# A change to a kernel

A Trainium2 kernel in raw Bass. Each change is traced through the code before it is run; then its result is given, and at the end why.

## The inputs

From the reference program:

~~~python
kernel_name = 'mk_adj_resnorm_d4_adj_r2_a3e782'
~~~

The reference program's inputs, by name, type and shape:

~~~text
x: float32 [64, 128, 128]
adj: float32 [128, 128]
L0_gnn_W1: float32 [256, 128]
L0_gnn_b1: float32 [256]
L0_gnn_g1: float32 [256]
L0_gnn_be1: float32 [256]
L0_gnn_W2: float32 [128, 256]
L0_gnn_b2: float32 [128]
L0_gnn_g2: float32 [128]
L0_gnn_be2: float32 [128]
L1_gnn_W1: float32 [128, 128]
L1_gnn_b1: float32 [128]
L1_gnn_W2: float32 [128, 128]
L1_gnn_b2: float32 [128]
L2_gnn_W_lin: float32 [128, 128]
L2_gnn_W_val: float32 [128, 128]
L2_gnn_a: float32 [4, 32]
L2_gnn_W_out: float32 [128, 128]
L2_gnn_src: int32 [256]
L2_gnn_dst: int32 [256]
L3_gnn_Wg0: float32 [128, 128]
L3_gnn_bg0: float32 [128]
L3_gnn_Wg1: float32 [128, 128]
L3_gnn_bg1: float32 [128]
L3_gnn_Wih: float32 [4, 512, 128]
L3_gnn_Whh: float32 [4, 512, 128]
L3_gnn_bih: float32 [4, 512]
L3_gnn_bhh: float32 [4, 512]
~~~

## The kernel

This version passes the check below. Parts that the changes do not touch are left out, as marked.

~~~python
from contextlib import ExitStack
import numpy as np
import concourse.bass as bass
from concourse import mybir
from concourse.alu_op_type import AluOpType as ALU
FP = mybir.dt.float32
ACT = mybir.ActivationFunctionType
AX = mybir.AxisListType
B, N, D = 64, 128, 128
HID = 256
E = 256
HEADS = 4
DH = D // HEADS
SKIPS = 4
TPG = 4
GW = TPG * D
G = B // TPG
NC0 = HID // 128
EPS = 1e-5
SLOPE = 0.2
COLS = ["b1a", "b1b", "g1a", "g1b", "be1a", "be1b", "b2", "g2", "be2", "l1b1", "l1b2", "bg0", "bg1", "att"]
COL = {name: k for k, name in enumerate(COLS)}
BIH = len(COLS)
BHH = BIH + 4 * SKIPS
NCOL = BHH + 4 * SKIPS
MATS = ["w1a", "w1b", "w2a", "w2b", "l1w1", "l1w2", "wlin", "wval", "wout", "wg0", "wg1"]
MAT = {name: k * 128 for k, name in enumerate(MATS)}
PROBES = 15
PASSES = 4
MID = N // 2
ROUNDS = 1
CUT = 16
DEFLATE = 2.0 * np.sqrt(2.0) / (8.0 * 2.0 ** -24)
TINY = 1e-30
FAR = 1e30
SMALL, HUGE = 1e-15, 1e15
FIRST = 8
SECOND = FIRST + 3 * G + 3
TURN = SECOND + 2 * G + 2
assert TURN + G + 2 < N - 2
EARLY = slice(0, B * 3 // 4)
LATE = slice(B * 3 // 4, B)
TAIL = 2
UNIT_B = {1: 4, 2: 8, 3: 8, 4: 16}
GATE_FN = [ACT.Sigmoid, ACT.Sigmoid, ACT.Tanh, ACT.Sigmoid]
def steps(eng, step, lag):
    head = lag + 2 + lag % 2
    for s in range(head):
        step(s, s % 2)
    with eng.Fori(head, G - 1, 2) as s:
        step(s, 0)
        step(s + 1, 1)
    for s in range(G, G + lag):
        step(s, s % 2)
def at(s, n):
    return isinstance(s, int) and s == n
def on(s, lag):
    return not isinstance(s, int) or 0 <= s - lag < G
def since(g, n):
    return not isinstance(g, int) or g >= n
def build(nc, x, adj, adj_t, cols, mats, wih, whh, edges, out):
    ctx = ExitStack()
    with ctx:
        def sb(name, *shape, dt=FP):
            return ctx.enter_context(nc.sbuf_tensor(name, [N, *shape], dt))
        def sem(name):
            return ctx.enter_context(nc.semaphore(name))
        bank = [ctx.enter_context(nc.psum_tensor(f"bank{k}", [128, 512], FP)) for k in range(8)]
        X = sb("X", B * D)
        H = sb("H", NC0 * B * N)
        V2 = H[:, 0:B * D]
        HT = H[:, B * D:2 * B * D]
        OT = sb("OT", B * N)
# ... lines 74 to 77 left out
        wih_sb = sb("wih_sb", SKIPS, 4 * D)
        whh_sb = sb("whh_sb", SKIPS, 4 * D)
# ... lines 80 to 91 left out
        A = sb("A", N)
        QT = sb("QT", N)
        VB = sb("VB", N)
        VV = [VB, sb("VC", N)]
        WW = sb("WW", N)
        rowb = sb("rowb", N)
        WB = sb("WB", N)
# ... lines 99 to 112 left out
        Z = sb("Z", N)
        gam = sb("gam", N)
        sg = sb("sg", 96)
        ZT = sb("ZT", N)
        U = sb("U", N)
        UT = sb("UT", N)
# ... lines 119 to 123 left out
        stx = sb("stx", B, 6)
        mean = sb("mean", B)
        rstd = sb("rstd", B)
        shift = gam[:, 0:B]
        lnt = sb("lnt", 4, B)
# ... lines 129 to 146 left out
        le, pr, scf, scb = [OT[:, k * 2 * E:(k + 1) * 2 * E].rearrange("p (c e) -> p c e", c=2) for k in range(4)]
        logit, attn = [OT[:, k * 2 * E:(k + 1) * 2 * E].rearrange("p (c e) -> p c e", c=2) for k in (4, 5)]
        bsum = sb("bsum", 4 * SKIPS)
        gate = [OT[:, h * 4 * GW:(h + 1) * 4 * GW].rearrange("p (g c) -> p g c", g=4) for h in range(2)]
        cell = [OT[:, (8 + h) * GW:(9 + h) * GW] for h in range(2)]
        tcel = [OT[:, (10 + h) * GW:(11 + h) * GW] for h in range(2)]
        hprev = [OT[:, (12 + h) * GW:(13 + h) * GW] for h in range(2)]
        fc = [OT[:, (14 + h) * GW:(15 + h) * GW] for h in range(2)]
# ... lines 155 to 166 left out
        s_act, s_acta = sem("act_done"), sem("act_asked")
        def stage_sems(prefix, names):
            return {n: sem(f"{prefix}_{n}") for n in names.split()}
        a0 = stage_sems("l0a", "agg agg_copied hid hid_copied")
# ... lines 171 to 173 left out
        g2 = stage_sems("l2a", "normed fed tr tr_copied proj q_copied v_copied gath gath_copied lrelu logit logit_copied")
        h2 = stage_sems("l2b", "vals weighted agg agg_copied res added")
        k3 = stage_sems("l3a", "normed fed agg agg_copied lin lin_biased lin_relu agg2 agg2_copied lin2 lin2_biased lin2_relu")
        m3 = stage_sems("lstm", "gates ig f gates_read cell tanh_cell h prod")
        o3 = stage_sems("out", "tr added scaled normed last")
        block = ctx.enter_context(nc.Block())
        def tile(t, g, k):
            return t[:, bass.ds(g * GW + k * D, D)]
        def group(t, g):
            return t[:, bass.ds(g * GW, GW)]
        def m(name):
            return mat[:, MAT[name]:MAT[name] + 128]
        def c(name):
            return col[:, COL[name]:COL[name] + 1]
        def sc(j):
            return sm[:, j:j + 1]
        RS, CS, DG, T0, DEG, DEG1, DC, DC1, POS, POS1, _, _, SQ, SQ1, DI, DI1, NT, NT1 = range(18)
        SIG, NRM2, SGN, LIVE, DEN, NEGC, PCOL, KDOT, VCOL, WCOL, NV, NW, TWOS = range(20, 33)
        NCV1, BETA = range(33, 35)
        DEAD = 47
        LO, HI, STEP, LAM, CNT, GAMR, N2, MX, LABS, LMAX, ROWS = range(36, 47)
        LSTM, done = [], 0
        for w in range(1, SKIPS + 1):
            pairs = B // UNIT_B[w] // 2
            LSTM.append((w, UNIT_B[w], pairs, done))
            done += pairs * 2 * w
        def win(w, b0, i):
            n = N // w
            return HT.rearrange("p (b t) -> p b t", t=N)[:, bass.ds(b0, UNIT_B[w]), i:i + (n - 1) * w + 1:w]
        def cut(t, w):
            n = UNIT_B[w] * (N // w)
            return t[:, 0:n].rearrange("p (b v) -> p b v", b=UNIT_B[w])
        @block.sync
        def _(sp):
            sp.dma_start(adj_sb[:, :], adj).then_inc(s_adj, 16)
            sp.dma_start(adjT_sb[:, :], adj_t).then_inc(s_adj, 16)
            sp.dma_start(col[:, :], cols).then_inc(s_mat, 16)
            sp.dma_start(mat[:, :], mats).then_inc(s_mat, 16)
            for k in range(4):
                b0, b1 = k * B // 4, (k + 1) * B // 4
                sp.dma_start(X[:, b0 * D:b1 * D].rearrange("p (b d) -> p b d", d=D),
                             x[b0:b1].rearrange("b n d -> n b d")).then_inc(s_x, 16)
            sp.dma_start(edge_i[:, :], edges).then_inc(s_w, 16)
            sp.dma_start(wih_sb[:, :, :], wih).then_inc(s_w, 16)
            sp.dma_start(whh_sb[:, :, :], whh).then_inc(s_w, 16)
            def store(g, normed, count):
                sp.wait_ge(normed, count)
                sp.dma_start(out[bass.ds(g * TPG, TPG)].rearrange("b n d -> n b d"),
                             group(X, g).rearrange("p (b d) -> p b d", d=D)).then_inc(s_store, 16)
            with sp.Fori(0, G - TAIL) as g:
                store(g, o3["normed"], g + 1)
            for g in range(G - TAIL, G):
                store(g, o3["last"], g - (G - TAIL) + 1)
            sp.wait_ge(s_store, 16 * G)
        @block.gpsimd
        def _(pool):
            gp = nc.gpsimd
            gp.memset(identw[:, :], 0.0).then_inc(s_const, 1)
            gp.memset(ones[:, :], 1.0).then_inc(s_const, 1)
            gp.memset(head_mask[:, :], 1.0).then_inc(s_const, 1)
            pool.wait_ge(s_const, 3)
            gp.affine_select(out=identw[:, :], in_=identw[:, :], compare_op=ALU.not_equal, fill=1.0, base=1,
                             pattern=[[-1, N + 2]], channel_multiplier=1).then_inc(s_const, 1)
            gp.affine_select(out=head_mask[:, :], in_=head_mask[:, :], compare_op=ALU.is_ge, fill=0.0, base=0,
                             pattern=[[-DH, HEADS]], channel_multiplier=1).then_inc(s_const, 1)
            pool.wait_ge(s_const, 5)
            gp.affine_select(out=head_mask[:, :], in_=head_mask[:, :], compare_op=ALU.is_ge, fill=0.0, base=DH - 1,
                             pattern=[[DH, HEADS]], channel_multiplier=-1).then_inc(s_const, 1)
            gp.iota(probe_idx[:, :], pattern=[[1, PROBES]], base=1, channel_multiplier=0,
                    allow_small_or_imprecise_dtypes=True).then_inc(s_const, 1)
            gp.iota(grid_idx[:, :], pattern=[[1, PROBES]], base=1, channel_multiplier=PROBES,
                    allow_small_or_imprecise_dtypes=True).then_inc(s_const, 1)
            gp.iota(part_idx[:, :], pattern=[[0, 1]], base=0, channel_multiplier=1,
                    allow_small_or_imprecise_dtypes=True).then_inc(s_const, 1)
            gp.iota(edge_idx[:, :], pattern=[[1, E]], base=0, channel_multiplier=0,
                    allow_small_or_imprecise_dtypes=True).then_inc(s_const, 1)
            for k in range(N - 2):
                pool.wait_ge(s_sq, k + 2)
                gp.tensor_scalar(lives[:, k + 1:k + 2], sc(SIG), TINY, None, ALU.is_gt)
                gp.tensor_scalar(sc(DEAD), sc(SIG), TINY, FAR, ALU.is_le, ALU.mult).then_inc(s_flag, 1)
        CONSTS = 10
        @block.vector
        def _(dve):
            v = nc.vector
            n = [0]
            pes, sqs, acts = [0], [0], [0]
            def did(ins):
                n[0] += 1
                ins.then_inc(s_vec, 1)
                return n[0]
            def link(ins):
                dve.wait_ge(s_vec, did(ins))
            def from_pe():
                pes[0] += 1
                dve.wait_ge(s_pe, pes[0])
            def from_sqrt():
                sqs[0] += 1
                dve.wait_ge(s_sqr, sqs[0])
            def from_act():
                acts[0] += 1
                dve.wait_ge(s_act, acts[0])
            def absolute(o, i):
                return v.scalar_tensor_tensor(out=o, in0=i, scalar=-1.0, in1=i, op0=ALU.mult, op1=ALU.max)
            def dot(o, a, b, tmp):
                return v.scalar_tensor_tensor(out=tmp, in0=a, scalar=1.0, in1=b, op0=ALU.mult, op1=ALU.mult,
                                              accum_out=o)
            def axpy(o, a, s, b):
                return v.scalar_tensor_tensor(out=o, in0=a, scalar=s, in1=b, op0=ALU.mult, op1=ALU.add)
# ... lines 282 to 308 left out
            v.scalar_tensor_tensor(out=A[:, :], in0=A[:, :], scalar=sc(DI), in1=bank[0][:, 0:N],
                                   op0=ALU.mult, op1=ALU.mult).then_inc(s_row, 1)
            def need(count):
                dve.wait_ge(s_vec, count)
            def finish_norm(Q=slice(0, B)):
                me, mo, qe, qo = stx[:, Q, 1], stx[:, Q, 4], stx[:, Q, 2], stx[:, Q, 5]
                did(v.tensor_tensor(lnt[:, 0, Q], me, mo, ALU.subtract))
                did(v.tensor_tensor(mean[:, Q], me, mo, ALU.add))
                link(v.tensor_tensor(lnt[:, 1, Q], qe, qo, ALU.add))
                did(v.tensor_tensor(lnt[:, 0, Q], lnt[:, 0, Q], lnt[:, 0, Q], ALU.mult))
                did(v.tensor_scalar(mean[:, Q], mean[:, Q], 0.5, None, ALU.mult))
                link(v.tensor_scalar(lnt[:, 1, Q], lnt[:, 1, Q], 1.0 / D, EPS, ALU.mult, ALU.add))
                axpy(lnt[:, 2, Q], lnt[:, 0, Q], 0.25, lnt[:, 1, Q]).then_inc(s_acta, 1)
                from_act()
                link(v.reciprocal(rstd[:, Q], lnt[:, 3, Q]))
            def normalise(g, signal):
                for k in range(TPG):
                    b = g * TPG + k
                    ins = v.tensor_scalar(tile(X, g, k), tile(X, g, k), mean[:, bass.ds(b, 1)],
                                          rstd[:, bass.ds(b, 1)], ALU.subtract, ALU.mult)
                ins.then_inc(signal, 1)
            def finish_batch(stats, k, gamma, beta, width):
                for j, st in enumerate(stats):
                    link(v.bn_aggr(bnp[:, 8 + 2 * j:10 + 2 * j], st))
                mv = bnp[:, 8:8 + 2 * width].rearrange("p (j t) -> p j t", t=2)
                v.tensor_scalar(bnp[:, 12:12 + width], mv[:, :, 1], EPS, None, ALU.add).then_inc(s_acta, 1)
                from_act()
                link(v.reciprocal(bnp[:, 12:12 + width], bnp[:, 14:14 + width]))
                link(v.tensor_tensor(bnp[:, k:k + width], gamma, bnp[:, 12:12 + width], ALU.mult))
                link(v.tensor_tensor(bnp[:, 12:12 + width], mv[:, :, 0], bnp[:, k:k + width], ALU.mult))
                v.tensor_tensor(bnp[:, k + width:k + 2 * width], beta, bnp[:, 12:12 + width],
                                ALU.subtract).then_inc(s_acta, 1)
# ... lines 341 to 368 left out
            def l0_second(k):
                g = k - TURN - 1
                if 0 <= g < G:
                    dve.wait_ge(d0["added"], g + 1)
                    for i in range(TPG):
                        v.bn_stats(stx[:, g * TPG + i, :], X[:, (g * TPG + i) * D:(g * TPG + i + 1) * D])
# ... lines 375 to 641 left out
            def add_and_stats(g, src, ready, signal):
                dve.wait_ge(ready, g + 1)
                v.tensor_tensor(group(X, g), src, group(X, g), ALU.add).then_inc(signal, 1)
                dve.wait_ge(signal, g + 1)
                for k in range(TPG):
                    v.bn_stats(stx[:, bass.ds(g * TPG + k, 1), :], tile(X, g, k))
# ... lines 648 to 705 left out
            link(v.tensor_tensor(scf[:, :, :], scf[:, :, :], scb[:, :, :], ALU.max))
            v.tensor_tensor(le[:, :, :], le[:, :, :], scf[:, :, :], ALU.subtract).then_inc(s_acta, 1)
            from_act()
            for k in range(2):
# ... lines 710 to 739 left out
            steps(dve, step, 2)
            def biased(dst, src, bias):
                return v.tensor_tensor(dst.rearrange("p (b d) -> p b d", d=D), src.rearrange("p (b d) -> p b d", d=D),
                                       bias[:, :].unsqueeze(1).to_broadcast([N, TPG, D]), ALU.add)
            def step(s, par):
# ... lines 745 to 755 left out
                if on(s, 4):
                    g = s - 4
                    dve.wait_ge(k3["lin2"], g + 1)
                    biased(group(HT, g), bank[3][:, :], B1T).then_inc(k3["lin2_biased"], 1)
            steps(dve, step, 4)
            for w, nb, pairs, first in LSTM:
                def body(pair):
                    for i in range(w):
                        for h in range(2):
                            u = pair * 2 * w + first + 2 * i + h
                            gt, ce = cut2(gate[h], w), cut(cell[h], w)
                            dve.wait_ge(m3["ig"], u + 1)
                            if i:
                                c1 = pair * 2 * (w - 1) + prods + 2 * (i - 1) + h + 1
                                v.tensor_tensor(gt[0], gt[0], gt[2], ALU.mult).then_inc(m3["prod"], 1)
                                dve.wait_ge(m3["f"], c1)
                                v.tensor_tensor(cut(fc[h], w), gt[1], ce, ALU.mult).then_inc(m3["prod"], 1)
                                dve.wait_ge(m3["prod"], 2 * c1)
                                v.tensor_tensor(ce, cut(fc[h], w), gt[0], ALU.add).then_inc(m3["cell"], 1)
                            else:
                                v.tensor_tensor(ce, gt[0], gt[2], ALU.mult).then_inc(m3["cell"], 1)
                        for h in range(2):
                            u = pair * 2 * w + first + 2 * i + h
                            gt = cut2(gate[h], w)
                            dve.wait_ge(m3["tanh_cell"], u + 1)
                            dst = cut(hprev[h], w) if i < w - 1 else win(w, (pair * 2 + h) * nb, w - 1)
                            v.tensor_tensor(dst, gt[3], cut(tcel[h], w), ALU.mult).then_inc(m3["h"], 1)
                prods = sum(p * 2 * (x - 1) for x, _, p, _ in LSTM if x < w)
                cut2 = lambda t, w: [cut(t[:, j, :], w) for j in range(4)]
                body(0)
                with dve.Fori(1, pairs) as pair:
                    body(pair)
            for g in range(G):
                w = slice(g * GW, (g + 1) * GW)
                dve.wait_ge(o3["tr"], g + 1)
                v.tensor_tensor(X[:, w], bank[g % 8][:, :], X[:, w], ALU.add).then_inc(o3["added"], 1)
                dve.wait_ge(o3["added"], g + 1)
                for k in range(TPG):
                    b = g * TPG + k
                    last = did(v.bn_stats(stx[:, b, :], X[:, b * D:(b + 1) * D]))
                if g % (G // 4) == G // 4 - 1:
                    need(last)
                    Q = slice((g + 1 - G // 4) * TPG, (g + 1) * TPG)
                    finish_norm(Q)
                    v.scalar_tensor_tensor(out=shift[:, Q], in0=mean[:, Q], scalar=-1.0, in1=rstd[:, Q],
                                           op0=ALU.mult, op1=ALU.mult).then_inc(o3["scaled"], 1)
            for g in range(G - TAIL, G):
                normalise(g, o3["last"])
        @block.scalar
        def _(act):
            a = nc.scalar
            asked = [0]
            def ask():
                asked[0] += 1
                act.wait_ge(s_acta, asked[0])
            act.wait_ge(s_sq, 1)
            a.activation(sm[:, SQ:SQ + 2], sm[:, DC:DC + 2], ACT.Sqrt).then_inc(s_sqr, 1)
            def norm_sqrt(Q=slice(0, B)):
                ask()
                a.activation(lnt[:, 3, Q], lnt[:, 2, Q], ACT.Sqrt).then_inc(s_act, 1)
            def l0_norm(k):
                if k == SECOND - 2:
                    ask()
                    a.activation(bnp[:, 14:16], bnp[:, 12:14], ACT.Sqrt).then_inc(s_act, 1)
                    ask()
                if k == TURN - 1:
                    ask()
                    a.activation(bnp[:, 14:15], bnp[:, 12:13], ACT.Sqrt).then_inc(s_act, 1)
                    ask()
                if k == TURN + G + 2:
                    norm_sqrt()
            def l0(k):
                s = k - FIRST - 1
                if 0 <= s < 3 * G:
# ... lines 830 to 835 left out
                    else:
                        act.wait_ge(a0["hid"], 2 * g + j + 1)
                        a.activation(H[:, g * GW + j * B * N:g * GW + j * B * N + GW], bank[4 + j][:, :], ACT.Identity,
                                     bias=col[:, COL["b1a"] + j:COL["b1a"] + j + 1]).then_inc(a0["hid_copied"], 1)
                s = k - SECOND + 2
                if 0 <= s < 2 * G:
# ... lines 842 to 852 left out
                if 0 <= g < G:
                    if g >= 2:
                        act.wait_ge(d0["tr"], g - 1)
                    a.activation(buf[0][g % 2][:, :], OT[:, g * GW:(g + 1) * GW], ACT.Identity, scale=bnp[:, 4:5],
                                 bias=bnp[:, 5:6]).then_inc(d0["affine"], 1)
            for k in range(N - 1):
                act.wait_ge(s_sq, k + 2)
                a.activation(sc(TWOS), sc(NRM2), ACT.Sqrt, scale=4.0).then_inc(s_sqr, 1)
                if k < N - 2:
                    act.wait_ge(s_spread, k + 1)
# ... lines 863 to 869 left out
            ask()
            a.activation(log_adj[:, :], log_adj[:, :], ACT.Ln).then_inc(s_act, 1)
            def feed_group(g, par, sems, used):
                act.wait_ge(sems["normed"], g + 1)
                if since(g, 2):
                    act.wait_ge(sems[used], g - 1)
                a.activation(feed[par][:, :], group(X, g), ACT.Copy).then_inc(sems["fed"], 1)
# ... lines 877 to 896 left out
            def step(s, par):
                if on(s, 1):
                    g = s - 1
                    q = (par - 1) % 2
                    act.wait_ge(g2["tr"], g + 1)
                    if since(g, 2):
                        act.wait_ge(g2["proj"], g - 1)
                    a.activation(buf[0][q][:, :], bank[0][:, :], ACT.Copy).then_inc(g2["tr_copied"], 1)
                if on(s, 2):
                    g = s - 2
                    act.wait_ge(g2["proj"], g + 1)
                    a.activation(group(V2, g), bank[2][:, :], ACT.Copy).then_inc(g2["v_copied"], 1)
                if on(s, 0):
                    feed_group(s, par, g2, "tr")
# ... lines 911 to 922 left out
            ask()
            a.activation(pr[:, :, :], le[:, :, :], ACT.Exp).then_inc(s_act, 1)
            def step(s, par):
                if at(s, G):
                    norm_sqrt(EARLY)
                if on(s, 1):
                    g = s - 1
                    q = (par - 1) % 2
                    act.wait_ge(h2["agg"], g + 1)
                    if since(g, 2):
                        act.wait_ge(h2["res"], g - 1)
                    a.activation(buf[0][q][:, :], bank[2][:, :], ACT.Copy).then_inc(h2["agg_copied"], 1)
            steps(act, step, 2)
            def step(s, par):
# ... lines 937 to 958 left out
                if on(s, 4):
                    g = s - 4
                    act.wait_ge(k3["lin2_biased"], g + 1)
                    a.activation(group(HT, g), group(HT, g), ACT.Relu).then_inc(k3["lin2_relu"], 1)
            steps(act, step, 4)
            for w, nb, pairs, first in LSTM:
                def body(pair, fresh):
                    for i in range(w):
                        for h in range(2):
                            u = pair * 2 * w + first + 2 * i + h
                            act.wait_ge(m3["gates"], u + 1)
                            if not (fresh and i == 0 and w == 1):
                                act.wait_ge(m3["h"], u - 1)
                            for j in (0, 2, 3) if i == 0 else (0, 2, 1, 3):
                                ins = a.activation(cut(gate[h][:, j, :], w), cut(bank[4 * h + j], w), GATE_FN[j],
                                                   bias=bsum[:, 4 * (w - 1) + j:4 * (w - 1) + j + 1])
                                if j == 2:
                                    ins.then_inc(m3["ig"], 1)
                                if j == 1:
                                    ins.then_inc(m3["f"], 1)
                            ins.then_inc(m3["gates_read"], 1)
                        for h in range(2):
                            u = pair * 2 * w + first + 2 * i + h
                            act.wait_ge(m3["cell"], u + 1)
                            a.activation(cut(tcel[h], w), cut(cell[h], w), ACT.Tanh).then_inc(m3["tanh_cell"], 1)
                body(0, True)
                with act.Fori(1, pairs) as pair:
                    body(pair, False)
            for q in range(4):
                Q = slice(q * B // 4, (q + 1) * B // 4)
                ask()
                a.activation(lnt[:, 3, Q], lnt[:, 2, Q], ACT.Sqrt).then_inc(s_act, 1)
                act.wait_ge(o3["scaled"], q + 1)
                for g in range(q * G // 4, min((q + 1) * G // 4, G - TAIL)):
                    for b in range(g * TPG, (g + 1) * TPG):
                        ins = a.activation(X[:, b * D:(b + 1) * D], X[:, b * D:(b + 1) * D], ACT.Identity,
                                           scale=rstd[:, b:b + 1], bias=shift[:, b:b + 1])
                    ins.then_inc(o3["normed"], 1)
        @block.tensor
        def _(pe):
            t = nc.tensor
            asked = [0]
            def ask():
                asked[0] += 1
                pe.wait_ge(s_ask, asked[0])
            def spread(dst, column, sel):
                return t.matmul(dst, column.to_broadcast([N, N]), sel, start=True, stop=True)
            def turn(dst, src):
                return t.transpose(dst, src, ident)
            def row_to_col(dst, rows):
                return t.transpose(dst, rows[0:1, :], ident[0:1, 0:1])
            def turn_col(dst, column):
                return t.transpose(dst, column.to_broadcast([N, N]), ident)
            ask()
            turn_col(bank[0][:, 0:N], sc(DI))
            turn_col(bank[0][:, N:2 * N], sc(DI1)).then_inc(s_pe, 1)
            def l0(k, half):
                w = slice(half * GW // 2, (half + 1) * GW // 2)
                s = k - FIRST
# ... lines 1018 to 1050 left out
                if 0 <= g < G:
                    if half == 0:
                        pe.wait_ge(d0["affine"], g + 1)
                        if g >= 2:
                            pe.wait_ge(d0["added"], g - 1)
                    done = d0["tr"]
                    for i in (2 * half, 2 * half + 1):
                        ins = turn(bank[3 + g % 2][:, i * N:(i + 1) * N], buf[0][g % 2][:, i * N:(i + 1) * N])
                if half == 1 and done is not None:
                    ins.then_inc(done, 1)
            pe.wait_ge(s_row, 1)
            spread(bank[0][:, 1:N], identw[:, 1:2], A[:, 1:N]).then_inc(s_pe, 1)
            pe.wait_ge(s_xrow, 1)
            row_to_col(bank[1][:, 0:1], VV[0]).then_inc(s_xturn, 1)
            for k in range(N - 2):
                J = slice(k + 1, N)
# ... lines 1067 to 1210 left out
            def step(s, par):
# ... lines 1212 to 1231 left out
                if on(s, 2):
                    g = s - 2
                    pe.wait_ge(h2["agg_copied"], g + 1)
                    if since(g, 1):
                        pe.wait_ge(h2["added"], g)
                    for k in range(TPG):
                        ins = t.matmul(bank[4][:, k * D:(k + 1) * D], buf[0][par][:, k * N:(k + 1) * N], m("wout"),
# ... lines 1239 to 1241 left out
            def step(s, par):
# ... lines 1243 to 1271 left out
                if on(s, 4):
                    g = s - 4
                    pe.wait_ge(k3["agg2_copied"], g + 1)
                    if since(g, 1):
                        pe.wait_ge(k3["lin2_biased"], g)
                    t.matmul(bank[3][:, :], m("wg1"), buf[2][par][:, :], start=True, stop=True
                             ).then_inc(k3["lin2"], 1)
            steps(pe, step, 4)
            pe.wait_ge(k3["lin2_relu"], G)
            for w, nb, pairs, first in LSTM:
                def body(pair, fresh):
                    for i in range(w):
                        for h in range(2):
                            u = pair * 2 * w + first + 2 * i + h
                            if not (fresh and i == 0 and w == 1):
                                pe.wait_ge(m3["gates_read"], u - 1)
                            if i == 0 and fresh and w > 1:
                                pe.wait_ge(m3["h"], first - 2 * (w - 1))
                            elif i == 0 and w > 1:
                                pe.wait_ge(m3["h"], first)
                            js = (0, 2, 3) if i == 0 else (0, 2, 1, 3)
                            for j in js:
                                ins = t.matmul(cut(bank[4 * h + j], w), wih_sb[:, w - 1, j * D:(j + 1) * D],
                                               win(w, (pair * 2 + h) * nb, i), start=True, stop=(i == 0))
                            if i:
                                pe.wait_ge(m3["h"], u - 1)
                                for j in js:
                                    ins = t.matmul(cut(bank[4 * h + j], w), whh_sb[:, w - 1, j * D:(j + 1) * D],
                                                   cut(hprev[h], w), start=False, stop=True)
                            ins.then_inc(m3["gates"], 1)
                body(0, True)
                with pe.Fori(1, pairs) as pair:
                    body(pair, False)
            pe.wait_ge(m3["gates_read"], done - 1)
            pe.wait_ge(m3["h"], done - 2 * SKIPS)
            for g in range(G):
                if g == 4:
                    pe.wait_ge(m3["gates_read"], done)
                if g == G // 2:
                    pe.wait_ge(m3["h"], done)
                if g >= 8:
                    pe.wait_ge(o3["added"], g - 7)
                for k in range(TPG):
                    b = g * TPG + k
                    ins = turn(bank[g % 8][:, k * N:(k + 1) * N], HT[:, b * N:(b + 1) * N])
                ins.then_inc(o3["tr"], 1)
def kernel(**inputs):
    import numpy as _np
    import concourse.bacc as _bacc
    from concourse import mybir as _mybir
    from concourse.bass_utils import run_bass_kernel_spmd as _run
    nc = _bacc.Bacc("TRN2", target_bir_lowering=False, num_devices=1)
    arrays = layout(**inputs)
    args = {k: nc.dram_tensor(k, a.shape, _mybir.dt.from_np(a.dtype), kind="ExternalInput").ap()
            for k, a in arrays.items()}
    out = nc.dram_tensor("out", (B, N, D), _mybir.dt.float32, kind="ExternalOutput").ap()
    build(nc, **args, out=out)
    r = _run(nc, [arrays], core_ids=[0])
    return r.results[0]["out"]
# ... lines 1331 to 1352 left out
~~~

## The check

Each version is built for the chip and then run in the instruction-level simulator with its race detector on. The run must end, and the outputs must be finite and agree with the reference within bounds. A version can fail by a data race, a semaphore race, a deadlock, NaN or inf, wrong values, a read of memory that it has not written, or a refusal by the build. The simulator fills memory that was never written with NaN and refuses most reads of bytes that still belong to an earlier tile. The race detector takes semaphore waits and drains, with what follows from them, as order. Queue order serves between TensorE's matmuls and transposes, except in the row-tile case below; on another engine it does not order a compute instruction's write after an earlier compute instruction's read, whatever the distance. It also counts as data races, when nothing orders them, two engines on one PSUM bank and 32-partition quadrant, reads included; two matmuls from different row tiles of one tiling mode into one bank and quadrant; and two Pool instructions in which different Q7 cores both read or both write the same 16 partitions, the cores being counted from each operand's start partition. A wait on an engine's compute instruction covers its earlier compute instructions. Most reads of SBUF or PSUM bytes last written under another tensor's name are refused, padding included.

## Change 1, to the kernel above

~~~diff
--- before.py
+++ after.py
@@ -40,8 +40,9 @@
 assert TURN + G + 2 < N - 2
 EARLY = slice(0, B * 3 // 4)
 LATE = slice(B * 3 // 4, B)
-TAIL = 2
-UNIT_B = {1: 4, 2: 8, 3: 8, 4: 16}
+UNIT_B = {1: 4, 2: 8, 3: 8, 4: 8}
+BLOCK = 2 * UNIT_B[4] // TPG
+UNIT_PAIRS = B // UNIT_B[4] // 2
 GATE_FN = [ACT.Sigmoid, ACT.Sigmoid, ACT.Tanh, ACT.Sigmoid]
 def steps(eng, step, lag):
     head = lag + 2 + lag % 2
@@ -147,6 +148,9 @@
         le, pr, scf, scb = [OT[:, k * 2 * E:(k + 1) * 2 * E].rearrange("p (c e) -> p c e", c=2) for k in range(4)]
         logit, attn = [OT[:, k * 2 * E:(k + 1) * 2 * E].rearrange("p (c e) -> p c e", c=2) for k in (4, 5)]
         bsum = sb("bsum", 4 * SKIPS)
+        xs = {w: [[V2[:, (w - 3) * 2048 + (h * w + i) * UNIT_B[w] * (N // w):][:, 0:UNIT_B[w] * (N // w)]
+                   for i in range(w)] for h in range(2)] for w in (3, 4)}
+        half = sb("half", 2 * UNIT_B[4])
         gate = [OT[:, h * 4 * GW:(h + 1) * 4 * GW].rearrange("p (g c) -> p g c", g=4) for h in range(2)]
         cell = [OT[:, (8 + h) * GW:(9 + h) * GW] for h in range(2)]
         tcel = [OT[:, (10 + h) * GW:(11 + h) * GW] for h in range(2)]
@@ -174,8 +178,8 @@
         g2 = stage_sems("l2a", "normed fed tr tr_copied proj q_copied v_copied gath gath_copied lrelu logit logit_copied")
         h2 = stage_sems("l2b", "vals weighted agg agg_copied res added")
         k3 = stage_sems("l3a", "normed fed agg agg_copied lin lin_biased lin_relu agg2 agg2_copied lin2 lin2_biased lin2_relu")
-        m3 = stage_sems("lstm", "gates ig f gates_read cell tanh_cell h prod")
-        o3 = stage_sems("out", "tr added scaled normed last")
+        m3 = stage_sems("lstm", "gates ig f gates_read cell tanh_cell h prod xs")
+        o3 = stage_sems("out", "tr added stats rstd rstd_step normed_pool normed_act normed_dve")
         block = ctx.enter_context(nc.Block())
         def tile(t, g, k):
             return t[:, bass.ds(g * GW + k * D, D)]
@@ -200,6 +204,16 @@
         def win(w, b0, i):
             n = N // w
             return HT.rearrange("p (b t) -> p b t", t=N)[:, bass.ds(b0, UNIT_B[w]), i:i + (n - 1) * w + 1:w]
+        def gate_bank(w, h, j):
+            if w < SKIPS:
+                return bank[4 * (1 - h) + j][:, :]
+            return bank[4 + 2 * h + j // 2][:, j % 2 * 256:(j % 2 + 1) * 256]
+        def gates_of(i):
+            return (0, 2, 3) if i == 0 else (0, 2, 1, 3)
+        def unit(w, pair, i, h):
+            return next(f for x, _, _, f in LSTM if x == w) + pair * 2 * w + 2 * i + h
+        def copies(w, pair, i, h):
+            return (0 if w == 3 else 24) + pair * 2 * w + 2 * i + h
         def cut(t, w):
             n = UNIT_B[w] * (N // w)
             return t[:, 0:n].rearrange("p (b v) -> p b v", b=UNIT_B[w])
@@ -216,14 +230,22 @@
             sp.dma_start(edge_i[:, :], edges).then_inc(s_w, 16)
             sp.dma_start(wih_sb[:, :, :], wih).then_inc(s_w, 16)
             sp.dma_start(whh_sb[:, :, :], whh).then_inc(s_w, 16)
-            def store(g, normed, count):
-                sp.wait_ge(normed, count)
+            def store(g):
                 sp.dma_start(out[bass.ds(g * TPG, TPG)].rearrange("b n d -> n b d"),
                              group(X, g).rearrange("p (b d) -> p b d", d=D)).then_inc(s_store, 16)
-            with sp.Fori(0, G - TAIL) as g:
-                store(g, o3["normed"], g + 1)
-            for g in range(G - TAIL, G):
-                store(g, o3["last"], g - (G - TAIL) + 1)
+            for g in range(G - BLOCK):
+                sp.wait_ge(o3["normed_pool"], (g + 1) * TPG)
+                store(g)
+            sp.wait_ge(o3["normed_act"], TPG)
+            store(G - 4)
+            sp.wait_ge(o3["normed_dve"], TPG)
+            store(G - 3)
+            sp.wait_ge(o3["normed_pool"], (G - BLOCK + 1) * TPG)
+            store(G - 2)
+            sp.wait_ge(o3["normed_act"], TPG + 2)
+            sp.wait_ge(o3["normed_dve"], TPG + 1)
+            sp.wait_ge(o3["normed_pool"], (G - BLOCK + 1) * TPG + 1)
+            store(G - 1)
             sp.wait_ge(s_store, 16 * G)
         @block.gpsimd
         def _(pool):
@@ -251,6 +273,44 @@
                 pool.wait_ge(s_sq, k + 2)
                 gp.tensor_scalar(lives[:, k + 1:k + 2], sc(SIG), TINY, None, ALU.is_gt)
                 gp.tensor_scalar(sc(DEAD), sc(SIG), TINY, FAR, ALU.is_le, ALU.mult).then_inc(s_flag, 1)
+            gp.memset(half[:, :], -0.5).then_inc(o3["rstd_step"], 1)
+            done_steps = [1]
+            def link(ins):
+                done_steps[0] += 1
+                ins.then_inc(o3["rstd_step"], 1)
+                pool.wait_ge(o3["rstd_step"], done_steps[0])
+            def normalise(b):
+                gp.tensor_scalar(X[:, b * D:(b + 1) * D], X[:, b * D:(b + 1) * D], mean[:, b:b + 1], rstd[:, b:b + 1],
+                                 ALU.subtract, ALU.mult).then_inc(o3["normed_pool"], 1)
+            for p in range(UNIT_PAIRS):
+                nb = 2 * UNIT_B[4]
+                Q = slice(p * nb, (p + 1) * nb)
+                me, mo, qe, qo = stx[:, Q, 1], stx[:, Q, 4], stx[:, Q, 2], stx[:, Q, 5]
+                pool.wait_ge(o3["stats"], (p + 1) * BLOCK)
+                gp.tensor_tensor(lnt[:, 0, Q], me, mo, ALU.subtract).then_inc(o3["rstd_step"], 1)
+                gp.tensor_tensor(mean[:, Q], me, mo, ALU.add).then_inc(o3["rstd_step"], 1)
+                done_steps[0] += 2
+                link(gp.tensor_tensor(lnt[:, 1, Q], qe, qo, ALU.add))
+                gp.tensor_tensor(lnt[:, 0, Q], lnt[:, 0, Q], lnt[:, 0, Q], ALU.mult).then_inc(o3["rstd_step"], 1)
+                gp.tensor_scalar(mean[:, Q], mean[:, Q], 0.5, None, ALU.mult).then_inc(o3["rstd_step"], 1)
+                done_steps[0] += 2
+                link(gp.tensor_scalar(lnt[:, 1, Q], lnt[:, 1, Q], 1.0 / D, EPS, ALU.mult, ALU.add))
+                link(gp.tensor_scalar(lnt[:, 0, Q], lnt[:, 0, Q], 0.25, None, ALU.mult))
+                link(gp.tensor_tensor(lnt[:, 2, Q], lnt[:, 0, Q], lnt[:, 1, Q], ALU.add))
+                link(gp.tensor_tensor(rstd[:, Q], lnt[:, 2, Q], half[:, :], ALU.pow))
+                link(gp.tensor_tensor(lnt[:, 0, Q], rstd[:, Q], rstd[:, Q], ALU.mult))
+                link(gp.tensor_tensor(lnt[:, 0, Q], lnt[:, 0, Q], lnt[:, 2, Q], ALU.mult))
+                link(gp.tensor_scalar(lnt[:, 0, Q], lnt[:, 0, Q], -0.5, 1.5, ALU.mult, ALU.add))
+                gp.tensor_tensor(rstd[:, Q], rstd[:, Q], lnt[:, 0, Q], ALU.mult).then_inc(o3["rstd"], 1)
+                if p < UNIT_PAIRS - 1:
+                    pool.wait_ge(o3["rstd"], p + 1)
+                    for b in range(p * nb, (p + 1) * nb):
+                        normalise(b)
+                else:
+                    link(gp.tensor_scalar(shift[:, Q], mean[:, Q], -1.0, None, ALU.mult))
+                    gp.tensor_tensor(shift[:, Q], shift[:, Q], rstd[:, Q], ALU.mult).then_inc(o3["rstd"], 1)
+                    for b in [(G - 2) * TPG + k for k in range(TPG)] + [B - 1]:
+                        normalise(b)
         CONSTS = 10
         @block.vector
         def _(dve):
@@ -758,49 +818,92 @@
                     dve.wait_ge(k3["lin2"], g + 1)
                     biased(group(HT, g), bank[3][:, :], B1T).then_inc(k3["lin2_biased"], 1)
             steps(dve, step, 4)
-            for w, nb, pairs, first in LSTM:
-                def body(pair):
-                    for i in range(w):
-                        for h in range(2):
-                            u = pair * 2 * w + first + 2 * i + h
-                            gt, ce = cut2(gate[h], w), cut(cell[h], w)
-                            dve.wait_ge(m3["ig"], u + 1)
-                            if i:
-                                c1 = pair * 2 * (w - 1) + prods + 2 * (i - 1) + h + 1
-                                v.tensor_tensor(gt[0], gt[0], gt[2], ALU.mult).then_inc(m3["prod"], 1)
-                                dve.wait_ge(m3["f"], c1)
-                                v.tensor_tensor(cut(fc[h], w), gt[1], ce, ALU.mult).then_inc(m3["prod"], 1)
-                                dve.wait_ge(m3["prod"], 2 * c1)
-                                v.tensor_tensor(ce, cut(fc[h], w), gt[0], ALU.add).then_inc(m3["cell"], 1)
-                            else:
-                                v.tensor_tensor(ce, gt[0], gt[2], ALU.mult).then_inc(m3["cell"], 1)
-                        for h in range(2):
-                            u = pair * 2 * w + first + 2 * i + h
-                            gt = cut2(gate[h], w)
-                            dve.wait_ge(m3["tanh_cell"], u + 1)
-                            dst = cut(hprev[h], w) if i < w - 1 else win(w, (pair * 2 + h) * nb, w - 1)
-                            v.tensor_tensor(dst, gt[3], cut(tcel[h], w), ALU.mult).then_inc(m3["h"], 1)
-                prods = sum(p * 2 * (x - 1) for x, _, p, _ in LSTM if x < w)
-                cut2 = lambda t, w: [cut(t[:, j, :], w) for j in range(4)]
-                body(0)
-                with dve.Fori(1, pairs) as pair:
-                    body(pair)
-            for g in range(G):
+            prods = [0]
+            def copy_window(w, pair, i, h):
+                if w == 3:
+                    dve.wait_ge(m3["h"], unit(2, pair, 1, 1) + 1)
+                else:
+                    dve.wait_ge(m3["h"], unit(3, pair, 2, 1) + 1)
+                v.tensor_copy(cut(xs[w][h][i], w), win(w, (pair * 2 + h) * UNIT_B[w], i)).then_inc(m3["xs"], 1)
+            def cell_state(w, pair, i, h):
+                u = unit(w, pair, i, h)
+                gt, ce = [cut(gate[h][:, j, :], w) for j in range(4)], cut(cell[h], w)
+                dve.wait_ge(m3["ig"], u + 1)
+                if i:
+                    v.tensor_tensor(gt[0], gt[0], gt[2], ALU.mult).then_inc(m3["prod"], 1)
+                    prods[0] += 1
+                    dve.wait_ge(m3["f"], prods[0])
+                    v.tensor_tensor(cut(fc[h], w), gt[1], ce, ALU.mult).then_inc(m3["prod"], 1)
+                    dve.wait_ge(m3["prod"], 2 * prods[0])
+                    v.tensor_tensor(ce, cut(fc[h], w), gt[0], ALU.add).then_inc(m3["cell"], 1)
+                else:
+                    v.tensor_tensor(ce, gt[0], gt[2], ALU.mult).then_inc(m3["cell"], 1)
+            def hidden(w, pair, i, h):
+                dve.wait_ge(m3["tanh_cell"], unit(w, pair, i, h) + 1)
+                dst = cut(hprev[h], w) if i < w - 1 else win(w, (pair * 2 + h) * UNIT_B[w], w - 1)
+                v.tensor_tensor(dst, cut(gate[h][:, 3, :], w), cut(tcel[h], w), ALU.mult).then_inc(m3["h"], 1)
+            def residual(g):
                 w = slice(g * GW, (g + 1) * GW)
                 dve.wait_ge(o3["tr"], g + 1)
-                v.tensor_tensor(X[:, w], bank[g % 8][:, :], X[:, w], ALU.add).then_inc(o3["added"], 1)
+                v.tensor_tensor(X[:, w], bank[g % BLOCK][:, :], X[:, w], ALU.add).then_inc(o3["added"], 1)
                 dve.wait_ge(o3["added"], g + 1)
-                for k in range(TPG):
+            def stats(g, ks):
+                for k in ks:
                     b = g * TPG + k
-                    last = did(v.bn_stats(stx[:, b, :], X[:, b * D:(b + 1) * D]))
-                if g % (G // 4) == G // 4 - 1:
-                    need(last)
-                    Q = slice((g + 1 - G // 4) * TPG, (g + 1) * TPG)
-                    finish_norm(Q)
-                    v.scalar_tensor_tensor(out=shift[:, Q], in0=mean[:, Q], scalar=-1.0, in1=rstd[:, Q],
-                                           op0=ALU.mult, op1=ALU.mult).then_inc(o3["scaled"], 1)
-            for g in range(G - TAIL, G):
-                normalise(g, o3["last"])
+                    ins = v.bn_stats(stx[:, b, :], X[:, b * D:(b + 1) * D])
+                if ks[-1] == TPG - 1:
+                    ins.then_inc(o3["stats"], 1)
+            def between(w, pair, i, h):
+                if w == 2 and pair == 3 and i == 1:
+                    for j in (0, 1, 2):
+                        copy_window(3, 0, (3 * h + j) // 2, (3 * h + j) % 2)
+                if w == 3 and pair < 3:
+                    copy_window(3, pair + 1, i, h)
+                if w == 3 and pair == 3:
+                    for j in {0: (0, 1), 1: (2, 3), 2: (4,), 3: (5,), 4: (6,), 5: (7,)}[2 * i + h]:
+                        copy_window(4, 0, j // 2, j % 2)
+                if w == 4 and pair < UNIT_PAIRS - 1:
+                    copy_window(4, pair + 1, i, h)
+                if w == 4 and pair:
+                    g = (pair - 1) * BLOCK
+                    slot = 2 * i + h
+                    if slot in (1, 3, 5):
+                        residual(g + slot // 2)
+                        stats(g + slot // 2, (0,))
+                    if slot in (2, 4, 6):
+                        stats(g + slot // 2 - 1, (1, 2, 3))
+                    if slot == 6:
+                        residual(g + 3)
+                        stats(g + 3, (0,))
+                    if slot == 7:
+                        stats(g + 3, (1, 2, 3))
+            last = None
+            for w, nb, pairs, first in LSTM:
+                for pair in range(pairs):
+                    for i in range(w):
+                        cell_state(w, pair, i, 0)
+                        if i == 0:
+                            if last:
+                                hidden(*last)
+                                between(*last)
+                            cell_state(w, pair, i, 1)
+                        hidden(w, pair, i, 0)
+                        between(w, pair, i, 0)
+                        if i:
+                            cell_state(w, pair, i, 1)
+                        if i < w - 1:
+                            hidden(w, pair, i, 1)
+                            between(w, pair, i, 1)
+                    last = (w, pair, w - 1, 1)
+            between(*last)
+            hidden(*last)
+            for g in range(G - BLOCK, G):
+                residual(g)
+                stats(g, (0, 1, 2, 3))
+            dve.wait_ge(o3["rstd"], UNIT_PAIRS)
+            for b in [(G - 3) * TPG + k for k in range(TPG)] + [B - 2]:
+                v.tensor_scalar(X[:, b * D:(b + 1) * D], X[:, b * D:(b + 1) * D], mean[:, b:b + 1], rstd[:, b:b + 1],
+                                ALU.subtract, ALU.mult).then_inc(o3["normed_dve"], 1)
         @block.scalar
         def _(act):
             a = nc.scalar
@@ -961,39 +1064,42 @@
                     act.wait_ge(k3["lin2_biased"], g + 1)
                     a.activation(group(HT, g), group(HT, g), ACT.Relu).then_inc(k3["lin2_relu"], 1)
             steps(act, step, 4)
+            def gates(w, pair, i, h):
+                u = unit(w, pair, i, h)
+                act.wait_ge(m3["gates"], u + 1)
+                if u >= 2:
+                    act.wait_ge(m3["h"], u - 1)
+                for j in gates_of(i):
+                    ins = a.activation(cut(gate[h][:, j, :], w), cut(gate_bank(w, h, j), w), GATE_FN[j],
+                                       bias=bsum[:, 4 * (w - 1) + j:4 * (w - 1) + j + 1])
+                    if j == 2:
+                        ins.then_inc(m3["ig"], 1)
+                    if j == 1:
+                        ins.then_inc(m3["f"], 1)
+                ins.then_inc(m3["gates_read"], 1)
+            def tanh_cell(w, pair, i, h):
+                act.wait_ge(m3["cell"], unit(w, pair, i, h) + 1)
+                a.activation(cut(tcel[h], w), cut(cell[h], w), ACT.Tanh).then_inc(m3["tanh_cell"], 1)
+            last = None
             for w, nb, pairs, first in LSTM:
-                def body(pair, fresh):
+                for pair in range(pairs):
                     for i in range(w):
-                        for h in range(2):
-                            u = pair * 2 * w + first + 2 * i + h
-                            act.wait_ge(m3["gates"], u + 1)
-                            if not (fresh and i == 0 and w == 1):
-                                act.wait_ge(m3["h"], u - 1)
-                            for j in (0, 2, 3) if i == 0 else (0, 2, 1, 3):
-                                ins = a.activation(cut(gate[h][:, j, :], w), cut(bank[4 * h + j], w), GATE_FN[j],
-                                                   bias=bsum[:, 4 * (w - 1) + j:4 * (w - 1) + j + 1])
-                                if j == 2:
-                                    ins.then_inc(m3["ig"], 1)
-                                if j == 1:
-                                    ins.then_inc(m3["f"], 1)
-                            ins.then_inc(m3["gates_read"], 1)
-                        for h in range(2):
-                            u = pair * 2 * w + first + 2 * i + h
-                            act.wait_ge(m3["cell"], u + 1)
-                            a.activation(cut(tcel[h], w), cut(cell[h], w), ACT.Tanh).then_inc(m3["tanh_cell"], 1)
-                body(0, True)
-                with act.Fori(1, pairs) as pair:
-                    body(pair, False)
-            for q in range(4):
-                Q = slice(q * B // 4, (q + 1) * B // 4)
-                ask()
-                a.activation(lnt[:, 3, Q], lnt[:, 2, Q], ACT.Sqrt).then_inc(s_act, 1)
-                act.wait_ge(o3["scaled"], q + 1)
-                for g in range(q * G // 4, min((q + 1) * G // 4, G - TAIL)):
-                    for b in range(g * TPG, (g + 1) * TPG):
-                        ins = a.activation(X[:, b * D:(b + 1) * D], X[:, b * D:(b + 1) * D], ACT.Identity,
-                                           scale=rstd[:, b:b + 1], bias=shift[:, b:b + 1])
-                    ins.then_inc(o3["normed"], 1)
+                        gates(w, pair, i, 0)
+                        if i == 0:
+                            if last:
+                                tanh_cell(*last)
+                            gates(w, pair, i, 1)
+                        tanh_cell(w, pair, i, 0)
+                        if i:
+                            gates(w, pair, i, 1)
+                        if i < w - 1:
+                            tanh_cell(w, pair, i, 1)
+                    last = (w, pair, w - 1, 1)
+            tanh_cell(*last)
+            act.wait_ge(o3["rstd"], UNIT_PAIRS + 1)
+            for b in [(G - 4) * TPG + k for k in range(TPG)] + [B - 4, B - 3]:
+                a.activation(X[:, b * D:(b + 1) * D], X[:, b * D:(b + 1) * D], ACT.Identity,
+                             scale=rstd[:, b:b + 1], bias=shift[:, b:b + 1]).then_inc(o3["normed_act"], 1)
         @block.tensor
         def _(pe):
             t = nc.tensor
@@ -1277,44 +1383,49 @@
                     t.matmul(bank[3][:, :], m("wg1"), buf[2][par][:, :], start=True, stop=True
                              ).then_inc(k3["lin2"], 1)
             steps(pe, step, 4)
-            pe.wait_ge(k3["lin2_relu"], G)
+            def turn_out(g):
+                p = g // BLOCK
+                pe.wait_ge(m3["h"], unit(4, p, 3, g % BLOCK * TPG // UNIT_B[4]) + 1)
+                if g >= BLOCK:
+                    pe.wait_ge(o3["added"], g - BLOCK + 1)
+                else:
+                    pe.wait_ge(m3["gates_read"], unit(4, 0, 0, 0))
+                for k in range(TPG):
+                    b = g * TPG + k
+                    ins = turn(bank[g % BLOCK][:, k * N:(k + 1) * N], HT[:, b * N:(b + 1) * N])
+                ins.then_inc(o3["tr"], 1)
             for w, nb, pairs, first in LSTM:
-                def body(pair, fresh):
+                for pair in range(pairs):
                     for i in range(w):
                         for h in range(2):
-                            u = pair * 2 * w + first + 2 * i + h
-                            if not (fresh and i == 0 and w == 1):
+                            u = unit(w, pair, i, h)
+                            if w == 1:
+                                pe.wait_ge(k3["lin2_relu"], u + 1)
+                                if u == 1:
+                                    pe.wait_ge(k3["lin2_biased"], G)
+                            if u >= 2:
                                 pe.wait_ge(m3["gates_read"], u - 1)
-                            if i == 0 and fresh and w > 1:
-                                pe.wait_ge(m3["h"], first - 2 * (w - 1))
-                            elif i == 0 and w > 1:
-                                pe.wait_ge(m3["h"], first)
-                            js = (0, 2, 3) if i == 0 else (0, 2, 1, 3)
-                            for j in js:
-                                ins = t.matmul(cut(bank[4 * h + j], w), wih_sb[:, w - 1, j * D:(j + 1) * D],
-                                               win(w, (pair * 2 + h) * nb, i), start=True, stop=(i == 0))
+                            if w == 2 and i == 0:
+                                pe.wait_ge(m3["h"], unit(1, 2 * pair + h, 0, 1) + 1)
+                            if w >= 3:
+                                pe.wait_ge(m3["xs"], copies(w, pair, i, h) + 1)
+                                x_in = cut(xs[w][h][i], w)
+                            else:
+                                x_in = win(w, (pair * 2 + h) * nb, i)
+                            for j in gates_of(i):
+                                ins = t.matmul(cut(gate_bank(w, h, j), w), wih_sb[:, w - 1, j * D:(j + 1) * D], x_in,
+                                               start=(w < SKIPS or i == 0 or j in (0, 2)), stop=(i == 0))
+                            if w == SKIPS and pair and h == 0 and i < 2:
+                                for q in (0, 1):
+                                    turn_out((pair - 1) * BLOCK + 2 * i + q)
                             if i:
                                 pe.wait_ge(m3["h"], u - 1)
-                                for j in js:
-                                    ins = t.matmul(cut(bank[4 * h + j], w), whh_sb[:, w - 1, j * D:(j + 1) * D],
-                                                   cut(hprev[h], w), start=False, stop=True)
+                                for j in gates_of(i):
+                                    ins = t.matmul(cut(gate_bank(w, h, j), w), whh_sb[:, w - 1, j * D:(j + 1) * D],
+                                                   cut(hprev[h], w), start=False, stop=(w < SKIPS or j in (1, 3)))
                             ins.then_inc(m3["gates"], 1)
-                body(0, True)
-                with pe.Fori(1, pairs) as pair:
-                    body(pair, False)
-            pe.wait_ge(m3["gates_read"], done - 1)
-            pe.wait_ge(m3["h"], done - 2 * SKIPS)
-            for g in range(G):
-                if g == 4:
-                    pe.wait_ge(m3["gates_read"], done)
-                if g == G // 2:
-                    pe.wait_ge(m3["h"], done)
-                if g >= 8:
-                    pe.wait_ge(o3["added"], g - 7)
-                for k in range(TPG):
-                    b = g * TPG + k
-                    ins = turn(bank[g % 8][:, k * N:(k + 1) * N], HT[:, b * N:(b + 1) * N])
-                ins.then_inc(o3["tr"], 1)
+            for g in range(G - BLOCK, G):
+                turn_out(g)
 def kernel(**inputs):
     import numpy as _np
     import concourse.bacc as _bacc
~~~

### Trace

1. Hunks in order.
- Constants: `UNIT_B[4]` 16 to 8, `TAIL` dropped, `BLOCK` = 4, `UNIT_PAIRS` = 4.
- Buffers: `xs` in `V2`, and new `half` [128, 16].
- Semaphores: `m3["xs"]` added; `o3` renamed.
- Helpers: `gate_bank`, `gates_of`, `unit`, `copies`.
- SP: stores wait on Pool, ACT and DVE counters.
- Pool: computes mean and rstd per 16 batches, and normalises.
- DVE: LSTM unrolled and skewed, window copies, residual and stats interleaved.
- ACT: skewed gates and tanh; final Sqrt gone.
- PE: gate matmuls from `xs`, two gates per bank at w=4, `turn_out` on banks 0-3.

2. Numbers. `LSTM` pairs are 8, 4, 4, 4 and `first` is 0, 16, 32, 56, with 88 units in all. Columns per unit: 512, 512, 8*42 = 336, 8*32 = 256. `xs[3]` spans 6*336 = 2016 columns from 0; `xs[4]` spans 8*256 from 2048 to 4096. `V2` has 8192 and `HT` begins after it, so nothing overlaps. `half` adds 64 bytes.

3. First banks. Could unit 0 hit a bank still being read by stage l3a? Its h=0 banks are 4-7. The last `lin2` matmul waited on `agg2_copied` 16, so only its own `bank[3]` remains unread. Unit 1 uses banks 0-3 and waits on `lin2_biased` G. Closed. The data is `HT` group u, covered by `lin2_relu` u+1, and w=1 units are exactly groups. The other l3a bank choices are left out, but they are drained anyway.

4. Bank reuse. Unit u waits on `gates_read` u-1, so units 0..u-2 have been read. ACT calls `gates` in u order: (i,0), then (i,1) in each branch. At the w=3 to w=4 change, unit 56 takes banks 4,5, last used by unit 54 and covered by 55. Unit 57 takes banks 6,7, also covered. `turn_out(0)` writes bank 0, last used by unit 55, and waits on `gates_read` 56. Closed.

5. Two gates in one bank at w=4: does a start clear a live sum? For i>0 the order is 0, 2, 1, 3 with start only on 0 and 2. Gate 0's start clears its bank's bits and sets columns 0-255. Gate 1 without start finds 256-511 clear and overwrites, and the `whh` matmuls then add everywhere. This matches the Trainium skill's PSUM page: first_mm only on the first matmul of the bank, disjoint columns. For i=0 gate 3 starts in gate 2's bank, but bits rather than data are cleared and gate 2 never accumulates. Stops on 1 and 3 come last in each bank. The turns issued between `wih` and `whh` go to banks 0-3, another zero region.

6. Skew and deadlock. DVE order at a new pair: cell(u), hidden(u-1), cell(u+1), hidden(u). ACT order: gates(u), tanh(u-1), gates(u+1), tanh(u). gates(u+1) needs `h` u, given by hidden(u-1), which needs only tanh(u-1). For i>0 both run gates, cell, tanh, hidden one half at a time, except that the pair's last tanh and hidden are left to the next pair or to after the loop. PE at u needs `h` u-1, meaning hidden(u-2). No cycle. `h`, `cell` and `tanh_cell` all rise in u order, so the thresholds name the right units.

7. Buffer reuse under the skew. `gate[h]` is rewritten after `h` u-1, so hidden(u-2) is finished. `tcel[h]` is covered by the same wait. `cell[h]` and `fc[h]` are rewritten by DVE after hidden(u-2) waited on `tanh_cell`, whose tanh waited on the cell write. The `ce` add waits on `prod` 2*prods; the first trip is 2, and `f` is incremented once per i>0 unit. `hprev[h]` is overwritten at u only after tanh_cell(u), which follows PE's gates(u). Closed.

8. Window copies. `between(2,3,1,0)` makes `xs` 1-3, and the (2,3,1,1) call, after cell_state(3,0,0,0), makes 4-6. Unit 32 needs 1, so that cell_state is not stuck. A middle trip: `between(3,1,0,0)` copies (3,2,0,0), count 13 = 12+1. w=3 totals 24. The slots of w=3, pair 3 copy 2, 2, 1, 1, 1, 1 for w=4, pair 0, giving 25-32; unit 56 needs 25. The last, (4,3,3,1), is 24+24+7+1 = 56. Reads of HT: copy (4,3,..) waits on `h` 56, and hidden(55) precedes hidden(56) and its `between`. Overwriting `xs[w][h][i]` follows hidden of the same unit, hence PE's read. Does hidden's in-place write of `win(..., w-1)` race the DVE copy's read? DVE queue order would not serve, but PE waited on `xs` before the gates that lead to this tanh. Closed.

9. w=2 inputs: unit (pair,0,h) covers groups 4pair+2h and +1, written by w=1 pair 2pair+h; the wait is `unit(1, 2*pair+h, 0, 1)+1`. Pair 3, h=1 waits on 16, correct.

10. `turn_out`. For pair 1, i=0, groups 0,1 wait on `h` 63 (unit 62); i=1, groups 2,3 wait on `h` 64. Pair 2: group 4 waits on `added` 1, and group 7 on 4, produced in slot 6 of pair 1. In the i=0 unit `ins` stays the last `wih` matmul, since the helper has its own `ins`; gates is incremented there and does not wait on the turns. The tail, groups 12-15, waits on `h` 87, 88 and `added` 9-12. DVE residual(g) waits on `tr` g+1; `between(*last)` before the last hidden finishes only stats(11), so PE's need for `h` 88 is met.

11. Pool arithmetic. `half` is step 1. Trip 0 goes to 3, link 4, then 6, link 7, then 8-13, matching `done_steps`. Every dependent Pool instruction has a wait; the unwaited pairs touch different rows of `lnt` or `mean`, and the following link covers both. The result is 0.25*(me-mo)^2 + (qe+qo)/D + EPS, raised to -0.5, plus one Newton step: the old value. Inputs: `stats` 4(p+1), incremented only when k=3 is included, in group order. All operands are SBUF, as Pool requires. Is `ALU.pow` between tensors legal on Pool? The Trainium skill does not say; no printed line refuses it. Old readers of `lnt`, `rstd` and `gam` precede the DVE stats wait or were awaited by DVE; some `gam` uses are left out.

12. Tail. `rstd` counts: 1, 2, 3, 4, then shift makes 5. DVE waits on 4; ACT waits on 5, so shift is ready. Pool's link on shift covers its own final rstd before its normalise. Batches: ACT 48-51, 60, 61; DVE 52-55, 62; Pool 0-47, 56-59, 63. SP waits: pool 4(g+1), act 4, dve 4, pool 52, then act 6, dve 5, pool 53. Each batch is done once, before its store. In-place X writes on ACT and Pool follow `stats`, after the bn_stats reads. The removed `s_acta`/`s_act` exchange disappears on both sides equally.

13. Weighing. No wait was found short, no cycle and no wrong index. The riskiest new access is the pair of accumulation groups in one bank at w=4, closed by `start=(w < SKIPS or i == 0 or j in (0, 2))`. The DVE rewrite of the copied window is closed by `pe.wait_ge(m3["xs"], ...)`. What remains is legality of pow on Pool and the left-out lines. The forecast is a pass.

Verdict before the run: it passes the check (chance of passing: 86 in 100).

### Result

The version passed the check. It also gave the right result on a Trainium2 chip.

## Why change 1 passed

A near version deadlocked:

~~~text
DeadlockException: Deadlock detected!
simulate(): machine quiescent with 28 timeline(s) still parked — deadlock:
  core 0 I-12096: parked on SemWait { wait: SyncWait { sync_type: semaphore, id: 189, ant_name: Some("out_rstd"), wait_mode: sem_ge_imm, wait_value: Some(4), wait_reg: None }, receive_overhead_ns: 7 }
  core 0 I-14278: parked on SemWait { wait: SyncWait { sync_type: semaphore, id: 189, ant_name: Some("out_rstd"), wait_mode: sem_ge_imm, wait_value: Some(5), wait_reg: None }, receive_overhead_ns: 8 }
[cut]
~~~

From that version to this one:

~~~diff
--- before.py
+++ after.py
@@ -896,4 +896,5 @@
                             between(w, pair, i, 1)
                     last = (w, pair, w - 1, 1)
+            between(*last)
             hidden(*last)
             for g in range(G - BLOCK, G):
~~~

The change delays part of each pair's follow-up work. `between` for a pair's last half-unit is called only after the next pair's first `cell_state`. For the final pair there is no next one, so `between(*last)` after the loop must do it.

There `last` is (4, 3, 3, 1), slot 7 with g = 8. The call runs `stats(g + 3, (1, 2, 3))`, the only place that increments `o3["stats"]` for group 11. With it, the loop and this call give 12 increments and the tail groups 12 to 15 give 4, so Pool's last `pool.wait_ge(o3["stats"], (p + 1) * BLOCK)` finds 16.

The near version lacks exactly that line. Its count ends at 15: p = 2 still passes on 12, borrowing a tail group's increment, but p = 3 waits for 16 for ever. `out_rstd` then stops at 3. The message shows parked waits on `out_rstd` for 4 and 5, which match DVE's `dve.wait_ge(o3["rstd"], UNIT_PAIRS)` and ACT's `UNIT_PAIRS + 1`. Pool's own parked wait is not in the printed part, so it is likely among the cut lines.

The deciding rule, that a wait is met only if enough increments are issued, is in the code's counts, and the message agrees.

The trace in hindsight. The forecast was right. Step 10 names the deciding call, `between(*last)`, and says that it finishes `stats(11)`; step 11 gives Pool's threshold of 4(p+1). The two were not joined into the total of 16 that the last trip needs, and step 13 ranks the shared gate bank as riskiest instead and names the copied window beside it. Step 11 left open whether `ALU.pow` between tensors is legal on Pool; the build, the check and the chip run settle that for this use. Step 3 rests partly on left-out l3a bank choices, and step 11 on left-out uses of `gam`; the pass found no fault there.

To carry over. When a loop is skewed so that a unit's follow-up work runs in the next trip, check that the last unit's work is issued after the loop, and add up every semaphore increment to the consumer's final threshold.
